# Start-up order of a pre-activation directional convolution: weight, tap and constant preparation split over separate semaphores

A Trainium2 kernel in raw Bass, reviewed for correctness before it was run.

## The reference

~~~python
import numpy as np
import jax
import jax.numpy as jnp
def _softmax(x, axis=-1):
    return jax.nn.softmax(x, axis=axis)
def _gelu(x):
    return jax.nn.gelu(x, approximate=True)
def _silu(x):
    return jax.nn.silu(x)
def _sigmoid(x):
    return jax.nn.sigmoid(x)
def _layernorm(x, axis=-1, eps=1e-5):
    m = jnp.mean(x, axis=axis, keepdims=True)
    v = jnp.var(x, axis=axis, keepdims=True)
    return (x - m) / jnp.sqrt(v + eps)
def _scatter_add(tgt, idx, src, axis=0):
    return tgt.at[idx].add(src)
def _segment_sum(src, seg, n):
    return jax.ops.segment_sum(src, seg, n)
kernel_name = 'mk_conv_preact_d1_conv_nchw256_efd0a5'
def setup_inputs(seed: int = 0):
    np.random.seed(seed)
    _w = jnp.asarray
    def _rec_inputs():
        import jax
        import jax.numpy as jnp
        _gk = jax.random.key(seed)
        x = -0.0003957 + 1 * jax.random.normal(jax.random.fold_in(_gk, 1), (16, 256, 56, 56), jnp.float32)
        return x
    x = _rec_inputs()
    def _L0_conv_setup():
        import jax, jax.numpy as jnp
        import numpy as np
        OFFSETS8 = ((0, 1), (0, -1), (1, 0), (-1, 0), (1, 1), (1, -1), (-1, 1), (-1, -1))
        DIRS = 8
        key = jax.random.key(seed)
        k1, k2, k3, k4 = jax.random.split(key, 4)
        B, C, H, W = (16, 256, 56, 56)
        x = jax.random.normal(k1, (B, C, H, W), dtype=jnp.float32)
        dw_weight = jax.random.normal(k2, (C, 1, 3, 3), dtype=jnp.float32) * 0.1
        pw_weight = jax.random.normal(k3, (DIRS * C, C), dtype=jnp.float32) * 0.05
        pw_bias = jax.random.normal(k4, (DIRS * C,), dtype=jnp.float32) * 0.01
        return {'x': x, 'dw_weight': dw_weight, 'pw_weight': pw_weight, 'pw_bias': pw_bias}
    _L0_conv_all = _L0_conv_setup()
    _L0_conv_in = {k: v for k, v in _L0_conv_all.items() if k in ('dw_weight', 'pw_weight', 'pw_bias', )}
    del _L0_conv_all
    return {
        "x": x,
        "L0_conv_dw_weight": _L0_conv_in["dw_weight"],
        "L0_conv_pw_weight": _L0_conv_in["pw_weight"],
        "L0_conv_pw_bias": _L0_conv_in["pw_bias"],
    }
def reference(x, L0_conv_dw_weight, L0_conv_pw_weight, L0_conv_pw_bias):
    import jax
    import jax.numpy as jnp
    def _L0_conv_ref(x, dw_weight, pw_weight, pw_bias):
        import jax, jax.numpy as jnp
        import numpy as np
        OFFSETS8 = ((0, 1), (0, -1), (1, 0), (-1, 0), (1, 1), (1, -1), (-1, 1), (-1, -1))
        DIRS = 8
        B, C, H, W = x.shape
        h = jax.lax.conv_general_dilated(x, dw_weight, window_strides=(1, 1), padding=((1, 1), (1, 1)), dimension_numbers=('NCHW', 'OIHW', 'NCHW'), feature_group_count=C)
        h = jax.nn.gelu(h, approximate=False)
        maps = jnp.einsum('bchw,oc->bohw', h, pw_weight) + pw_bias[None, :, None, None]
        maps = maps.reshape(B, DIRS, C, H, W)
        out = jnp.zeros_like(x)
        for i, (dx, dy) in enumerate(OFFSETS8):
            diff = jnp.roll(x, shift=(dy, dx), axis=(-2, -1)) - x
            out = out + maps[:, i] * diff
        return out
    def _gn(v, G=32, eps=1e-5):
        B_, C_, H_, W_ = v.shape
        g = v.reshape(B_, G, C_ // G, H_, W_)
        m = jnp.mean(g, axis=(2, 3, 4), keepdims=True)
        s = jnp.var(g, axis=(2, 3, 4), keepdims=True)
        return ((g - m) / jnp.sqrt(s + eps)).reshape(v.shape)
    def _ln_c(v, eps=1e-6):
        m = jnp.mean(v, axis=1, keepdims=True)
        s = jnp.var(v, axis=1, keepdims=True)
        return (v - m) / jnp.sqrt(s + eps)
    def _ln_t(v, eps=1e-5):
        m = jnp.mean(v, axis=-1, keepdims=True)
        s = jnp.var(v, axis=-1, keepdims=True)
        return (v - m) / jnp.sqrt(s + eps)
    def _to_tokens(v):
        B_, C_, H_, W_ = v.shape
        return v.reshape(B_, C_, H_ * W_).transpose(0, 2, 1)
    def _from_tokens(t, like):
        B_, C_, H_, W_ = like.shape
        return t.transpose(0, 2, 1).reshape(B_, C_, H_, W_)
    x = x + _L0_conv_ref(_gn(x), L0_conv_dw_weight, L0_conv_pw_weight, L0_conv_pw_bias)
    return x
_drawn_inputs = setup_inputs
def setup_inputs(seed=0):
    import zlib
    import numpy as np
    out = dict(_drawn_inputs(seed))
    spreads = {}
    factors = {}
    for name, (base, spread) in spreads.items():
        noise = np.random.default_rng([zlib.crc32(name.encode()), seed]).standard_normal(out[name].shape)
        drawn = base * np.exp(spread * noise) if base else spread * noise
        out[name] = jnp.asarray(drawn.astype(out[name].dtype))
    for name, factor in factors.items():
        out[name] = (out[name] * factor).astype(out[name].dtype)
    return out
~~~

## The kernel before

This version passed the check below.

~~~python
import concourse.bass as bass
from concourse import mybir
from contextlib import ExitStack
def preact_directional_conv(nc, x, pw_t, pw_b, dw, out):
    F32, F32R = mybir.dt.float32, mybir.dt.float32r
    ALU, ACT, AX = mybir.AluOpType, mybir.ActivationFunctionType, mybir.AxisListType
    P = 128
    B, C, H, W = x.shape
    HALVES = C // P
    DIRS = 8
    ROWS = 8
    TILES = H // ROWS
    PX = ROWS * W
    HP, WP = H + 2, W + 2
    TR = ROWS + 2
    PLANE = HP * WP
    GROUP = 8
    EPS = 1e-5
    STEPS = 2 * TILES
    BODIES = B // 2
    BANK = 512
    E3 = (ROWS + 1) * WP
    E1 = ROWS * WP
    PAIRS = ((0, 1, 1, WP), (2, 3, 3, 1), (4, 7, 0, WP + 1), (6, 5, 2, WP - 1))
    NP = len(PAIRS)
    TAPS_PE = ((0, 1, 2, 3), (0, 1, 2, 3))
    TAPS_DVE = tuple(tuple(t for t in range(9) if t not in pe) for pe in TAPS_PE)
    ND = max(len(t) for t in TAPS_PE)
    def taps_before(n, g):
        return n * (len(TAPS_DVE[0]) + len(TAPS_DVE[1])) + sum(len(t) for t in TAPS_DVE[:g])
    PAIRS_BODY = STEPS * HALVES * NP
    GROUPS = [q % 3 for q in range(PAIRS_BODY - 1)] + [1]
    def last_user(q):
        p = q - 1
        while GROUPS[p % PAIRS_BODY] != GROUPS[q]:
            p -= 1
        return p
    x_src = x.rearrange("b (g p) h w -> b g p h w", p=P)
    out_dst = out.rearrange("b (g p) h w -> b p g (h w)", p=P)
    ctx = ExitStack()
    with ctx:
        def sb(name, shape, dt=F32):
            return ctx.enter_context(nc.sbuf_tensor(name, shape, dt))
        def sem(name):
            return ctx.enter_context(nc.semaphore(name))
        def window(base, dims):
            return bass.AP(base.tensor, base.offset, [list(base.ap[0])] + [list(d) for d in dims])
        GUARD = 2
        xpad_t = [sb(f"xpad{i}", [P, GUARD + HALVES * PLANE]) for i in range(2)]
        xpad = [t[:, GUARD:].rearrange("p (g r c) -> p g r c", g=HALVES, c=WP) for t in xpad_t]
        xn = [sb(f"xn{i}", [P, HALVES, TR, WP]) for i in range(2)]
        xhi = [sb(f"xhi{i}", [P, HALVES, TR, WP], F32R) for i in range(2)]
        xlo = [sb(f"xlo{i}", [P, HALVES, TR, WP], F32R) for i in range(2)]
        hid = [sb(f"hid{i}", [P, HALVES, PX]) for i in range(2)]
        hhi = [sb(f"hhi{i}", [P, HALVES, PX], F32R) for i in range(2)]
        hlo = [sb(f"hlo{i}", [P, HALVES, PX], F32R) for i in range(2)]
        ediff = [sb(f"ediff{i}", [P, 3 * E3 + E1]) for i in range(2)]
        acc = [sb(f"acc{i}", [P, 2, PX]) for i in range(2)]
        outb = [sb(f"outb{i}", [P, HALVES, PX]) for i in range(2)]
        w_raw = xpad_t[1][:, 0:HALVES * DIRS * C].rearrange("p (k m) -> p k m", k=HALVES)
        w_hi = sb("w_hi", [P, HALVES, DIRS * C], F32R)
        w_lo = sb("w_lo", [P, HALVES, DIRS * C], F32R)
        dw_f = sb("dw_f", [P, HALVES, 9])
        dw_hi = sb("dw_hi", [P, HALVES, 9], F32R)
        dw_lo = sb("dw_lo", [P, HALVES, 9])
        diag_hi = sb("diag_hi", [P, HALVES, ND, P], F32R)
        diag_lo = sb("diag_lo", [P, HALVES, ND, P], F32R)
        ident = sb("ident", [P, P])
        pb_f = sb("pb_f", [P, HALVES, DIRS])
        zeros = sb("zeros", [P, HALVES, 1, WP])
        neg_half = sb("neg_half", [P, HALVES])
        bn = sb("bn", [P, HALVES, TILES, 6])
        moments = sb("moments", [P, 32])
        mom_t = sb("mom_t", [P, 32])
        sums = sb("sums", [P, 4])
        mean_t = sb("mean_t", [P, 32])
        dev_t = sb("dev_t", [P, 32])
        devs_t = sb("devs_t", [P, 32])
        mean_b = sb("mean_b", [P, 32])
        devs_b = sb("devs_b", [P, 32])
        var_eps = sb("var_eps", [P, HALVES])
        neg_mean = sb("neg_mean", [P, HALVES])
        rstd = [sb(f"rstd{i}", [P, HALVES]) for i in range(2)]
        shift = [sb(f"shift{i}", [P, HALVES]) for i in range(2)]
        bias = [sb(f"bias{i}", [P, HALVES, DIRS]) for i in range(2)]
        psum = ctx.enter_context(nc.psum_tensor("psum", [P, 8, BANK], F32))
        def conv_bank(g):
            return psum[:, g, 0:PX]
        def maps(q):
            b = 2 + 2 * GROUPS[q % PAIRS_BODY]
            return psum[:, b:b + 2, 0:PX]
        weights_in = sem("weights_in")
        x_in = [sem(f"x_in{i}") for i in range(2)]
        out_sent = [sem(f"out_sent{i}") for i in range(2)]
        consts = sem("consts")
        split = sem("split")
        stat = sem("stat")
        scales = sem("scales")
        wraps = sem("wraps")
        xn_s = sem("xn_s")
        xhi_s = sem("xhi_s")
        xlo_s = sem("xlo_s")
        conv_s = sem("conv_s")
        tap_s = sem("tap_s")
        gelu_s = sem("gelu_s")
        hhi_s = sem("hhi_s")
        hlo_s = sem("hlo_s")
        ediff_s = sem("ediff_s")
        maps_s = sem("maps_s")
        biased_s = sem("biased_s")
        prod_s = sem("prod_s")
        acc_s = sem("acc_s")
        fold_s = sem("fold_s")
        final_s = sem("final_s")
        PROD0, ACC0, FINAL0 = NP, NP - 1, HALVES
        STAT = HALVES * TILES + 13
        CONSTS_FIRST, CONSTS = 5, 8
        block = ctx.enter_context(nc.Block())
        def loop(engine, body):
            with engine.Fori(0, BODIES - 1) as i:
                body(i * STEPS, i * 2, False)
            body((BODIES - 1) * STEPS, (BODIES - 1) * 2, True)
        @block.sync
        def _(sp):
            def load_image(b, par):
                for g in range(HALVES):
                    sp.dma_start(xpad[par][:, g, 1:H + 1, 1:W + 1], x_src[b, g]).then_inc(x_in[par], 16)
            load_image(0, 0)
            sp.dma_start(dw_f[:], dw.rearrange("(g p) t -> p g t", p=P)).then_inc(weights_in, 16)
            sp.dma_start(pb_f[:], pw_b).then_inc(weights_in, 16)
            sp.dma_start(w_raw, pw_t.rearrange("(k p) m -> p k m", p=P)).then_inc(weights_in, 16)
            sp.wait_ge(split, 2)
            def body(n0, b0, last):
                for nl in range(STEPS):
                    t, par = nl % TILES, (nl // TILES) % 2
                    if t == 0 and not (last and nl):
                        sp.wait_ge(final_s, n0 * 2 + nl * 2 + FINAL0)
                        load_image(b0 + par + 1, 1 - par)
                    sp.wait_ge(final_s, n0 * 2 + (nl * 2 + 2 + FINAL0))
                    sp.dma_start(out_dst[b0 + par, :, :, t * PX:(t + 1) * PX],
                                 outb[nl % 2][:]).then_inc(out_sent[nl % 2], 16)
            loop(sp, body)
            for par in range(2):
                sp.wait_ge(out_sent[par], 16 * B * TILES // 2)
        @block.gpsimd
        def _(pool):
            nc.gpsimd.memset(ident[:], 0.0).then_inc(consts, 1)
            pool.wait_ge(consts, 1)
            nc.gpsimd.affine_select(out=ident[:], in_=ident[:], compare_op=ALU.not_equal, fill=1.0, base=0,
                                    pattern=[[-1, P]], channel_multiplier=1).then_inc(consts, 1)
            nc.gpsimd.memset(neg_half[:], -0.5).then_inc(consts, 1)
            nc.gpsimd.memset(zeros[:], 0.0).then_inc(consts, 1)
            nc.gpsimd.memset(moments[:], 0.0).then_inc(consts, 1)
            nc.gpsimd.memset(xpad_t[0][:, 0:GUARD], 0.0).then_inc(consts, 1)
            for par in range(2):
                nc.gpsimd.memset(xn[par][:], 0.0).then_inc(consts, 1)
            pool.wait_ge(split, 2)
            nc.gpsimd.memset(xpad_t[1][:, 0:GUARD], 0.0).then_inc(consts, 1)
            pool.sem_inc(final_s, FINAL0)
            def norm_scales(j, par):
                pool.wait_ge(stat, j * STAT + STAT)
                nc.gpsimd.tensor_tensor(rstd[par][:], var_eps[:], neg_half[:], ALU.pow).then_inc(scales, 1)
                pool.wait_ge(scales, j * 3 + 1)
                nc.gpsimd.tensor_tensor(shift[par][:], neg_mean[:], rstd[par][:], ALU.mult).then_inc(scales, 1)
                nc.gpsimd.tensor_tensor(bias[par][:], pb_f[:], window(rstd[par][:], [[1, HALVES], [0, DIRS]]),
                                        ALU.mult).then_inc(scales, 1)
            def split_x(n, nl):
                par = nl % 2
                pool.wait_ge(xhi_s, n + 1)
                nc.gpsimd.tensor_tensor(xlo[par][:], xn[par][:], xhi[par][:].bitcast(F32),
                                        ALU.subtract).then_inc(xlo_s, 1)
            def split_h(n, nl):
                par = nl % 2
                pool.wait_ge(hhi_s, n + 1)
                nc.gpsimd.tensor_tensor(hlo[par][:], hid[par][:], hhi[par][:].bitcast(F32),
                                        ALU.subtract).then_inc(hlo_s, 1)
            def differences(n, nl, b, g):
                t, par = nl % TILES, (nl // TILES) % 2
                top = GUARD + g * PLANE + t * ROWS * WP
                above = xpad_t[par][:, top - 1:top]
                center = xpad_t[par][:, top + WP:top + WP + 1]
                left = xpad_t[par][:, top + WP - 1:top + WP]
                if t == 0 and g == 0:
                    pool.wait_ge(wraps, b * 4 + 4)
                pool.wait_ge(prod_s, n * 2 * NP + (g * NP - NP + PROD0))
                nc.gpsimd.tensor_tensor(
                    window(ediff[g][:, 0:1], [[E3, 3], [1, E3]]), window(above, [[1, 3], [1, E3]]),
                    window(center, [[0, 3], [1, E3]]), ALU.subtract).then_inc(ediff_s, 1)
                nc.gpsimd.tensor_tensor(
                    ediff[g][:, 3 * E3:], window(left, [[1, E1]]), window(center, [[1, E1]]),
                    ALU.subtract).then_inc(ediff_s, 1)
            def finish(n, nl, g):
                t, par = nl % TILES, (nl // TILES) % 2
                if g == 0:
                    pool.wait_ge(out_sent[nl % 2], (n - nl) * 8 + 16 * (nl // 2))
                pool.wait_ge(acc_s, n * 2 * (NP - 1) + (g + 1) * (NP - 1) + ACC0)
                o = outb[nl % 2][:, g, :]
                nc.gpsimd.tensor_tensor(o, acc[g][:, 0, :], acc[g][:, 1, :], ALU.subtract).then_inc(fold_s, 1)
                pool.wait_ge(fold_s, n * 2 + g + 1)
                o = o.rearrange("p (r c) -> p r c", c=W)
                nc.gpsimd.tensor_tensor(o, o, xpad[par][:, g, t * ROWS + 1:(t + 1) * ROWS + 1, 1:W + 1],
                                        ALU.add).then_inc(final_s, 1)
            norm_scales(0, 0)
            split_x(0, 0)
            split_x(1, 1)
            differences(0, 0, 0, 0)
            split_h(0, 0)
            split_x(2, 2)
            def body(n0, b0, last):
                for nl in range(STEPS):
                    t, par, n = nl % TILES, nl // TILES, n0 + nl
                    for g in range(HALVES):
                        if g == 0:
                            differences(n, nl, b0 + par, 1)
                            if not (last and nl + 1 >= STEPS):
                                split_h(n + 1, nl + 1)
                        else:
                            if not (last and nl + 1 >= STEPS):
                                differences(n + 1, nl + 1, b0 + (nl + 1) // TILES, 0)
                            if not (last and nl + 3 >= STEPS):
                                split_x(n + 3, nl + 3)
                            if t == 3 and not (last and par):
                                norm_scales(b0 + par + 1, 1 - par)
                        finish(n, nl, g)
            loop(pool, body)
        @block.scalar
        def _(act):
            def wrap(b, par):
                act.wait_ge(x_in[par], (b - par) * 16 + 32)
                v = xpad[par]
                nc.scalar.copy(v[:, :, 1:H + 1, 0:1], v[:, :, 1:H + 1, W:W + 1]).then_inc(wraps, 1)
                nc.scalar.copy(v[:, :, 1:H + 1, W + 1:WP], v[:, :, 1:H + 1, 1:2]).then_inc(wraps, 1)
                act.wait_ge(wraps, b * 4 + 2)
                nc.scalar.copy(v[:, :, 0:1, :], v[:, :, H:H + 1, :]).then_inc(wraps, 1)
                nc.scalar.copy(v[:, :, H + 1:HP, :], v[:, :, 1:2, :]).then_inc(wraps, 1)
            def normalise(nl, b):
                t, par, ip = nl % TILES, nl % 2, (nl // TILES) % 2
                r0, r1 = (1 if t == 0 else 0), (TR - 1 if t == TILES - 1 else TR)
                if t == 0:
                    nc.scalar.copy(xn[par][:, :, 0:1, :], zeros[:]).then_inc(xn_s, 1)
                    act.wait_ge(scales, b * 3 + 3)
                if t == TILES - 1:
                    nc.scalar.copy(xn[par][:, :, TR - 1:TR, :], zeros[:]).then_inc(xn_s, 1)
                for g in range(HALVES):
                    nc.scalar.activation(
                        xn[par][:, g, r0:r1, 1:W + 1], xpad[ip][:, g, t * ROWS + r0:t * ROWS + r1, 1:W + 1],
                        ACT.Identity, bias=shift[ip][:, g:g + 1], scale=rstd[ip][:, g:g + 1]).then_inc(xn_s, 1)
            def split_x_hi(nl, b):
                t, par = nl % TILES, nl % 2
                act.wait_ge(xn_s, b * (2 * TILES + 2) + (2 * (t + 1) + 1 + (t == TILES - 1)))
                nc.scalar.copy(xhi[par][:], xn[par][:]).then_inc(xhi_s, 1)
            def gelu(n, nl, g):
                act.wait_ge(tap_s, taps_before(n, g + 1))
                nc.scalar.activation(hid[nl % 2][:, g, :], conv_bank(g), ACT.Gelu).then_inc(gelu_s, 1)
            def split_h_hi(n, nl):
                act.wait_ge(gelu_s, n * 2 + 2)
                nc.scalar.copy(hhi[nl % 2][:], hid[nl % 2][:]).then_inc(hhi_s, 1)
            def add_bias(n0, q, k):
                ip, g = (q // (2 * NP * TILES)) % 2, (q // NP) % 2
                for side in range(2):
                    d = PAIRS[k][side]
                    act.wait_ge(maps_s, n0 * (4 * NP) + (2 * q + side + 1))
                    m = maps(q)[:, side, :]
                    nc.scalar.activation(m, m, ACT.Identity, bias=bias[ip][:, g, d:d + 1],
                                         scale=rstd[ip][:, g:g + 1]).then_inc(biased_s, 1)
            wrap(0, 0)
            act.wait_ge(consts, CONSTS)
            normalise(0, 0)
            split_x_hi(0, 0)
            normalise(1, 0)
            split_x_hi(1, 0)
            gelu(0, 0, 0)
            gelu(0, 0, 1)
            split_h_hi(0, 0)
            normalise(2, 0)
            split_x_hi(2, 0)
            gelu(1, 1, 0)
            def body(n0, b0, last):
                for nl in range(STEPS):
                    t, par, n = nl % TILES, nl // TILES, n0 + nl
                    more = lambda k: not (last and nl + k >= STEPS)
                    b3 = b0 + (nl + 3) // TILES
                    q = nl * 2 * NP
                    add_bias(n0, q, 0)
                    if more(1):
                        gelu(n + 1, nl + 1, 1)
                    add_bias(n0, q + 1, 1)
                    if more(1):
                        split_h_hi(n + 1, nl + 1)
                    add_bias(n0, q + 2, 2)
                    if more(3):
                        normalise(nl + 3, b3)
                    add_bias(n0, q + 3, 3)
                    if more(3):
                        split_x_hi(nl + 3, b3)
                    add_bias(n0, q + 4, 0)
                    if more(2):
                        gelu(n + 2, nl + 2, 0)
                    add_bias(n0, q + 5, 1)
                    if t == 2 and not (last and par):
                        wrap(b0 + par + 1, 1 - par)
                    add_bias(n0, q + 6, 2)
                    add_bias(n0, q + 7, 3)
            loop(act, body)
        @block.vector
        def _(dve):
            def image_stats(b, par, first, count):
                for c in range(first, first + count):
                    g, t = divmod(c, TILES)
                    if c == 0:
                        dve.wait_ge(x_in[par], (b - par) * 16 + 32)
                    nc.vector.bn_stats(bn[:, g, t, :], xpad[par][:, g, 1 + t * ROWS:1 + (t + 1) * ROWS, 1:W + 1]
                                       ).then_inc(stat, 1)
            def group_stats(b):
                done = [HALVES * TILES]
                def then(ins):
                    ins.then_inc(stat, 1)
                    done[0] += 1
                def wait():
                    dve.wait_ge(stat, b * STAT + done[0])
                by8 = lambda v: v.rearrange("p (a e) -> p a e", e=GROUP)
                wide = lambda v: window(v, [[1, 32 // GROUP], [0, GROUP]])
                wait()
                for g in range(HALVES):
                    then(nc.vector.bn_aggr(moments[:, 2 * g:2 * g + 2], bn[:, g, :, :].rearrange("p t s -> p (t s)")))
                wait()
                then(nc.vector.transpose(mom_t[:], moments[:]))
                wait()
                then(nc.vector.reduce_sum(sums[:], by8(mom_t[:]), axis=AX.X))
                wait()
                then(nc.vector.tensor_scalar(by8(mean_t[:]), wide(sums[:]), 1.0 / GROUP, None, ALU.mult))
                wait()
                then(nc.vector.tensor_tensor(dev_t[:], mom_t[:], mean_t[:], ALU.subtract))
                wait()
                then(nc.vector.tensor_tensor(dev_t[:], dev_t[:], dev_t[:], ALU.mult))
                wait()
                then(nc.vector.reduce_sum(sums[:], by8(dev_t[:]), axis=AX.X))
                wait()
                then(nc.vector.tensor_scalar(by8(devs_t[:]), wide(sums[:]), 1.0 / GROUP, None, ALU.mult))
                wait()
                then(nc.vector.transpose(mean_b[:], mean_t[:]))
                then(nc.vector.transpose(devs_b[:], devs_t[:]))
                wait()
                then(nc.vector.scalar_tensor_tensor(var_eps[:], mean_b[:, 1:4:2], EPS, devs_b[:, 0:3:2],
                                                    ALU.add, ALU.add))
                then(nc.vector.tensor_scalar(neg_mean[:], mean_b[:, 0:3:2], -1.0, None, ALU.mult))
            def multiply(n0, q, k):
                m, g = q // NP, (q // NP) % 2
                if k == 0:
                    dve.wait_ge(ediff_s, n0 * 4 + (2 * m + 2))
                    dve.wait_ge(final_s, n0 * 2 + (m - 1 + FINAL0))
                dve.wait_ge(biased_s, n0 * (4 * NP) + (2 * q + 2))
                _, _, e, step = PAIRS[k]
                diff = window(ediff[g][:, e * E3 + 1:e * E3 + 2], [[step, 2], [WP, ROWS], [1, W]])
                a = maps(q).rearrange("p s (r c) -> p s r c", c=W)
                to = acc[g][:].rearrange("p s (r c) -> p s r c", c=W) if k == 0 else a
                nc.vector.tensor_tensor(to, a, diff, ALU.mult).then_inc(prod_s, 1)
            def accumulate(n0, q, k):
                m, g = q // NP, (q // NP) % 2
                dve.wait_ge(prod_s, n0 * (2 * NP) + (q + 1 + PROD0))
                if k > 1:
                    dve.wait_ge(acc_s, n0 * 2 * (NP - 1) + (m * (NP - 1) + k - 1 + ACC0))
                nc.vector.tensor_tensor(acc[g][:], maps(q), acc[g][:], ALU.add).then_inc(acc_s, 1)
            def tap(n, nl, g, j):
                if j >= len(TAPS_DVE[g]):
                    return
                ky, kx = divmod(TAPS_DVE[g][j], 3)
                if j == 0:
                    dve.wait_ge(conv_s, n * 2 + (g + 1))
                else:
                    dve.wait_ge(tap_s, taps_before(n, g) + j)
                bank = conv_bank(g).rearrange("p (r c) -> p r c", c=W)
                nc.vector.scalar_tensor_tensor(
                    bank, xn[nl % 2][:, g, ky:ky + ROWS, kx:kx + W], dw_f[:, g, TAPS_DVE[g][j]:TAPS_DVE[g][j] + 1],
                    bank, ALU.mult, ALU.add).then_inc(tap_s, 1)
            dve.wait_ge(consts, CONSTS_FIRST)
            image_stats(0, 0, 0, HALVES * TILES)
            group_stats(0)
            dve.wait_ge(weights_in, 48)
            nc.vector.tensor_copy(w_hi[:], w_raw).then_inc(split, 1)
            dve.wait_ge(split, 1)
            nc.vector.tensor_tensor(w_lo[:], w_raw, w_hi[:].bitcast(F32), ALU.subtract).then_inc(split, 1)
            nc.vector.tensor_copy(dw_hi[:], dw_f[:]).then_inc(split, 1)
            dve.wait_ge(split, 3)
            nc.vector.tensor_tensor(dw_lo[:], dw_f[:], dw_hi[:].bitcast(F32), ALU.subtract).then_inc(split, 1)
            dve.wait_ge(split, 4)
            for g in range(HALVES):
                for j, t in enumerate(TAPS_PE[g]):
                    for diag, w in ((diag_hi, dw_hi[:].bitcast(F32)), (diag_lo, dw_lo[:])):
                        nc.vector.tensor_scalar(diag[:, g, j, :], ident[:], w[:, g, t:t + 1], None,
                                                ALU.mult).then_inc(split, 1)
            dve.sem_inc(prod_s, PROD0)
            dve.sem_inc(acc_s, ACC0)
            for n in range(2):
                for g in range(HALVES):
                    for j in range(9):
                        tap(n, n, g, j)
            MEASURE = {(1, 1): 3, (2, 0): 4, (2, 1): 4, (3, 0): 3}
            def body(n0, b0, last):
                for nl in range(STEPS):
                    t, par, n = nl % TILES, nl // TILES, n0 + nl
                    first = 0
                    for g in range(HALVES):
                        q = (nl * 2 + g) * NP
                        taps = not (last and nl + 2 >= STEPS)
                        def beside(j):
                            if taps:
                                tap(n + 2, nl + 2, g, j)
                        measure = MEASURE.get((t, g), 0) if not (last and par) else 0
                        done = sum(v for k, v in MEASURE.items() if k < (t, g))
                        multiply(n0, q, 0)
                        if measure:
                            image_stats(b0 + par + 1, 1 - par, done, measure)
                        multiply(n0, q + 1, 1)
                        beside(0)
                        accumulate(n0, q + 1, 1)
                        beside(1)
                        multiply(n0, q + 2, 2)
                        beside(2)
                        accumulate(n0, q + 2, 2)
                        beside(3)
                        multiply(n0, q + 3, 3)
                        beside(4)
                        accumulate(n0, q + 3, 3)
                        for j in range(5, 9):
                            beside(j)
                        if (t, g) == (3, 0) and not (last and par):
                            group_stats(b0 + par + 1)
            loop(dve, body)
        @block.tensor
        def _(pe):
            def conv(n, nl, g):
                par, bank = nl % 2, conv_bank(g)
                pe.wait_ge(xhi_s, n + 1)
                if not (isinstance(n, int) and n == 0):
                    pe.wait_ge(gelu_s, n * 2 + (g - 1))
                def products(diag, xs, start, stop):
                    for j, t in enumerate(TAPS_PE[g]):
                        ky, kx = divmod(t, 3)
                        last = nc.tensor.matmul(bank, diag[:, g, j, :], xs[par][:, g, ky:ky + ROWS, kx:kx + W],
                                                start=start and j == 0, stop=stop and j == len(TAPS_PE[g]) - 1)
                    return last
                products(diag_hi, xhi, True, False)
                products(diag_lo, xhi, False, False)
                pe.wait_ge(xlo_s, n + 1)
                products(diag_hi, xlo, False, True).then_inc(conv_s, 1)
            def pointwise(n0, n, nl, q, k):
                par, g = nl % 2, (q // NP) % 2
                p = last_user(q)
                if p % NP == 0:
                    pe.wait_ge(prod_s, n0 * (2 * NP) + (p + 1 + PROD0))
                else:
                    pe.wait_ge(acc_s, n0 * 2 * (NP - 1) + ((p // NP) * (NP - 1) + p % NP + ACC0))
                if g == 0 and k == 0:
                    pe.wait_ge(hhi_s, n + 1)
                for side in range(2):
                    col = PAIRS[k][side] * C + g * P
                    steps = [(w, hhi, kk) for kk in range(HALVES) for w in (w_hi, w_lo)]
                    steps += [(w_hi, hlo, kk) for kk in range(HALVES)]
                    for s, (w, h, kk) in enumerate(steps):
                        if g == 0 and k == 0 and side == 0 and s == 2 * HALVES:
                            pe.wait_ge(hlo_s, n + 1)
                        last = nc.tensor.matmul(maps(q)[:, side, :], w[:, kk, col:col + P], h[par][:, kk, :],
                                                start=s == 0, stop=s == len(steps) - 1)
                    last.then_inc(maps_s, 1)
            pe.wait_ge(split, 4 + 2 * sum(len(t) for t in TAPS_PE))
            for n in range(2):
                for g in range(HALVES):
                    conv(n, n, g)
            def body(n0, b0, last):
                for nl in range(STEPS):
                    n = n0 + nl
                    for g in range(HALVES):
                        q = (nl * 2 + g) * NP
                        pointwise(n0, n, nl, q, 0)
                        if not (last and nl + 2 >= STEPS):
                            conv(n + 2, nl + 2, g)
                        for k in range(1, NP):
                            pointwise(n0, n, nl, q + k, k)
            loop(pe, body)
def kernel(x, L0_conv_dw_weight, L0_conv_pw_weight, L0_conv_pw_bias):
    import numpy as np
    import concourse.bacc as bacc
    from concourse.bass_utils import run_bass_kernel_spmd
    x = np.ascontiguousarray(x)
    arrays = {
        "x": x,
        "pw_t": np.ascontiguousarray(np.asarray(L0_conv_pw_weight).T),
        "pw_b": np.ascontiguousarray(np.asarray(L0_conv_pw_bias).reshape(8, -1, 128).transpose(2, 1, 0)),
        "dw": np.ascontiguousarray(L0_conv_dw_weight).reshape(x.shape[1], 9),
    }
    nc = bacc.Bacc("TRN2", target_bir_lowering=False, num_devices=1)
    args = {k: nc.dram_tensor(k, a.shape, mybir.dt.from_np(a.dtype), kind="ExternalInput").ap()
            for k, a in arrays.items()}
    out = nc.dram_tensor("out", x.shape, mybir.dt.float32, kind="ExternalOutput").ap()
    preact_directional_conv(nc, out=out, **args)
    r = run_bass_kernel_spmd(nc, [arrays], core_ids=[0])
    return r.results[0]["out"]
~~~

## The change

The start-up is rearranged so that the tap diagonals and the first convolutions no longer wait for the 2 MB-class pointwise weight load and its high/low split. The small loads get `small_in` and the tap split gets `taps_split`. VectorE zeroes the unused columns of `moments` itself instead of waiting for GpSimd. GpSimd runs `norm_scales`, the first two `split_x` calls and the first `differences` before it waits for the weights and clears the second image buffer's guard. TensorE waits for the pointwise weights only after its two warm-up convolutions.

~~~diff
--- before.py
+++ after.py
@@ -89,12 +89,14 @@
         def maps(q):
             b = 2 + 2 * GROUPS[q % PAIRS_BODY]
             return psum[:, b:b + 2, 0:PX]
         weights_in = sem("weights_in")
+        small_in = sem("small_in")
         x_in = [sem(f"x_in{i}") for i in range(2)]
         out_sent = [sem(f"out_sent{i}") for i in range(2)]
         consts = sem("consts")
         split = sem("split")
+        taps_split = sem("taps_split")
         stat = sem("stat")
         scales = sem("scales")
         wraps = sem("wraps")
         xn_s = sem("xn_s")
@@ -112,10 +114,10 @@
         acc_s = sem("acc_s")
         fold_s = sem("fold_s")
         final_s = sem("final_s")
         PROD0, ACC0, FINAL0 = NP, NP - 1, HALVES
-        STAT = HALVES * TILES + 13
-        CONSTS_FIRST, CONSTS = 5, 8
+        STAT = HALVES * TILES + 14
+        CONSTS = 7
         block = ctx.enter_context(nc.Block())
         def loop(engine, body):
             with engine.Fori(0, BODIES - 1) as i:
                 body(i * STEPS, i * 2, False)
@@ -125,10 +127,10 @@
             def load_image(b, par):
                 for g in range(HALVES):
                     sp.dma_start(xpad[par][:, g, 1:H + 1, 1:W + 1], x_src[b, g]).then_inc(x_in[par], 16)
             load_image(0, 0)
-            sp.dma_start(dw_f[:], dw.rearrange("(g p) t -> p g t", p=P)).then_inc(weights_in, 16)
-            sp.dma_start(pb_f[:], pw_b).then_inc(weights_in, 16)
+            sp.dma_start(dw_f[:], dw.rearrange("(g p) t -> p g t", p=P)).then_inc(small_in, 16)
+            sp.dma_start(pb_f[:], pw_b).then_inc(small_in, 16)
             sp.dma_start(w_raw, pw_t.rearrange("(k p) m -> p k m", p=P)).then_inc(weights_in, 16)
             sp.wait_ge(split, 2)
             def body(n0, b0, last):
                 for nl in range(STEPS):
@@ -149,14 +151,11 @@
             nc.gpsimd.affine_select(out=ident[:], in_=ident[:], compare_op=ALU.not_equal, fill=1.0, base=0,
                                     pattern=[[-1, P]], channel_multiplier=1).then_inc(consts, 1)
             nc.gpsimd.memset(neg_half[:], -0.5).then_inc(consts, 1)
             nc.gpsimd.memset(zeros[:], 0.0).then_inc(consts, 1)
-            nc.gpsimd.memset(moments[:], 0.0).then_inc(consts, 1)
             nc.gpsimd.memset(xpad_t[0][:, 0:GUARD], 0.0).then_inc(consts, 1)
             for par in range(2):
                 nc.gpsimd.memset(xn[par][:], 0.0).then_inc(consts, 1)
-            pool.wait_ge(split, 2)
-            nc.gpsimd.memset(xpad_t[1][:, 0:GUARD], 0.0).then_inc(consts, 1)
             pool.sem_inc(final_s, FINAL0)
             def norm_scales(j, par):
                 pool.wait_ge(stat, j * STAT + STAT)
                 nc.gpsimd.tensor_tensor(rstd[par][:], var_eps[:], neg_half[:], ALU.pow).then_inc(scales, 1)
@@ -199,12 +198,17 @@
                 pool.wait_ge(fold_s, n * 2 + g + 1)
                 o = o.rearrange("p (r c) -> p r c", c=W)
                 nc.gpsimd.tensor_tensor(o, o, xpad[par][:, g, t * ROWS + 1:(t + 1) * ROWS + 1, 1:W + 1],
                                         ALU.add).then_inc(final_s, 1)
+            pool.wait_ge(consts, CONSTS)
+            pool.wait_ge(small_in, 32)
             norm_scales(0, 0)
             split_x(0, 0)
             split_x(1, 1)
             differences(0, 0, 0, 0)
+            pool.wait_ge(split, 2)
+            nc.gpsimd.memset(xpad_t[1][:, 0:GUARD], 0.0).then_inc(consts, 1)
+            pool.wait_ge(consts, CONSTS + 1)
             split_h(0, 0)
             split_x(2, 2)
             def body(n0, b0, last):
                 for nl in range(STEPS):
@@ -320,8 +324,9 @@
                     dve.wait_ge(stat, b * STAT + done[0])
                 by8 = lambda v: v.rearrange("p (a e) -> p a e", e=GROUP)
                 wide = lambda v: window(v, [[1, 32 // GROUP], [0, GROUP]])
                 wait()
+                then(nc.vector.memset(moments[:, 2 * HALVES:], 0.0))
                 for g in range(HALVES):
                     then(nc.vector.bn_aggr(moments[:, 2 * g:2 * g + 2], bn[:, g, :, :].rearrange("p t s -> p (t s)")))
                 wait()
                 then(nc.vector.transpose(mom_t[:], moments[:]))
@@ -372,24 +377,25 @@
                 bank = conv_bank(g).rearrange("p (r c) -> p r c", c=W)
                 nc.vector.scalar_tensor_tensor(
                     bank, xn[nl % 2][:, g, ky:ky + ROWS, kx:kx + W], dw_f[:, g, TAPS_DVE[g][j]:TAPS_DVE[g][j] + 1],
                     bank, ALU.mult, ALU.add).then_inc(tap_s, 1)
-            dve.wait_ge(consts, CONSTS_FIRST)
             image_stats(0, 0, 0, HALVES * TILES)
             group_stats(0)
-            dve.wait_ge(weights_in, 48)
-            nc.vector.tensor_copy(w_hi[:], w_raw).then_inc(split, 1)
-            dve.wait_ge(split, 1)
-            nc.vector.tensor_tensor(w_lo[:], w_raw, w_hi[:].bitcast(F32), ALU.subtract).then_inc(split, 1)
-            nc.vector.tensor_copy(dw_hi[:], dw_f[:]).then_inc(split, 1)
-            dve.wait_ge(split, 3)
-            nc.vector.tensor_tensor(dw_lo[:], dw_f[:], dw_hi[:].bitcast(F32), ALU.subtract).then_inc(split, 1)
-            dve.wait_ge(split, 4)
+            dve.wait_ge(small_in, 32)
+            nc.vector.tensor_copy(dw_hi[:], dw_f[:]).then_inc(taps_split, 1)
+            dve.wait_ge(taps_split, 1)
+            nc.vector.tensor_tensor(dw_lo[:], dw_f[:], dw_hi[:].bitcast(F32), ALU.subtract).then_inc(taps_split, 1)
+            dve.wait_ge(taps_split, 2)
+            dve.wait_ge(consts, 2)
             for g in range(HALVES):
                 for j, t in enumerate(TAPS_PE[g]):
                     for diag, w in ((diag_hi, dw_hi[:].bitcast(F32)), (diag_lo, dw_lo[:])):
                         nc.vector.tensor_scalar(diag[:, g, j, :], ident[:], w[:, g, t:t + 1], None,
-                                                ALU.mult).then_inc(split, 1)
+                                                ALU.mult).then_inc(taps_split, 1)
+            dve.wait_ge(weights_in, 16)
+            nc.vector.tensor_copy(w_hi[:], w_raw).then_inc(split, 1)
+            dve.wait_ge(split, 1)
+            nc.vector.tensor_tensor(w_lo[:], w_raw, w_hi[:].bitcast(F32), ALU.subtract).then_inc(split, 1)
             dve.sem_inc(prod_s, PROD0)
             dve.sem_inc(acc_s, ACC0)
             for n in range(2):
                 for g in range(HALVES):
@@ -462,12 +468,13 @@
                             pe.wait_ge(hlo_s, n + 1)
                         last = nc.tensor.matmul(maps(q)[:, side, :], w[:, kk, col:col + P], h[par][:, kk, :],
                                                 start=s == 0, stop=s == len(steps) - 1)
                     last.then_inc(maps_s, 1)
-            pe.wait_ge(split, 4 + 2 * sum(len(t) for t in TAPS_PE))
+            pe.wait_ge(taps_split, 2 + 2 * sum(len(t) for t in TAPS_PE))
             for n in range(2):
                 for g in range(HALVES):
                     conv(n, n, g)
+            pe.wait_ge(split, 2)
             def body(n0, b0, last):
                 for nl in range(STEPS):
                     n = n0 + nl
                     for g in range(HALVES):
~~~

## The check

The check is the build for the chip, then a run in the instruction-level simulator with its race detector on. The run must end, and the outputs must be finite and agree with the reference within bounds. The ways it can end:

A. it passes
B. a data race: two accesses to the same memory (SBUF, PSUM or DRAM) that nothing orders, a PSUM bank conflict among them
C. a semaphore race: a wait that different increments can meet, or an increment or clear that is not ordered with a wait and can change what the wait sees
D. deadlock or hang: instructions wait on each other for ever, whether the build finds the cycle, the simulator stops, or the run times out
E. NaN or inf turns up in an output or on the way
F. wrong values: finite, but they differ from the reference by more than the check allows
G. a read of memory that was never written or still holds another tile's data, or an access out of bounds
H. the build refuses the kernel: no space, an operand or instruction that the hardware rules do not allow, or a check of the builder such as low-precision accumulation
I. the chip stops the program with an error

## The review, before the run

The steady-state loops differ only by the `memset` in `group_stats`. The risk therefore lies in orderings the old prologue waits gave for free, and in the recounted constants.

**Counts.**
- `consts`: ident memset 1, affine_select 2, neg_half 3, zeros 4, guard of `xpad_t[0]` 5, two `xn` memsets 7. `CONSTS = 7` is right, and the later guard memset makes 8, which is what `CONSTS + 1` awaits.
- `stat`: `HALVES * TILES` = 14. In `group_stats`, memset 1, bn_aggr 3, transpose 4, reduce 5, scale 6, subtract 7, square 8, reduce 9, scale 10, two transposes 12, var_eps 13, neg_mean 14. So `STAT` = 28 matches. `done[0]` advances inside `then`, so the internal waits follow.
- `taps_split`: dw_hi 1, dw_lo 2, then 2 halves × 4 taps × 2 = 16, total 18. TensorE waits for 2 + 2·8 = 18.
- `split`: now only w_hi and w_lo, total 2. SP, GpSimd and TensorE all wait for 2.
- `small_in`: two DMAs, waited at the full 32. `weights_in`: one DMA, waited at 16. No wait takes a partial DMA count.

**Orderings that lost an old wait.**
- `ident`: VectorE now has `dve.wait_ge(consts, 2)` before the diagonals. Later GpSimd increments follow without a wait, but all come from one engine in order. The old wait at 5 had the same form.
- `neg_half` and the guard of `xpad_t[0]`: GpSimd now waits for its own `consts` at 7 before `norm_scales`. This replaces the old path through VectorE and `stat`.
- `pb_f`: it was covered by `split`; now `pool.wait_ge(small_in, 32)` covers it. `dw_f` is covered by VectorE's own wait.
- `moments`: columns 4 to 31 are zeroed by VectorE and columns 0 to 3 written by `bn_aggr`. The `wait()` at 17 precedes the transpose. On later images the first `wait()` also covers the previous image's transpose, so there is no WAR hazard and no unwritten read.
- `w_hi`, `w_lo`: `pe.wait_ge(split, 2)` stands before the first `pointwise`. The warm-up `conv` calls read only the diagonals, `xhi` and `xlo`.
- Halo columns of `xn`: ACT waits for `consts` 7 before `normalise`. VectorE taps follow through `xhi_s` and `conv_s`.

**Least trusted place: `xpad_t[1]`, which doubles as `w_raw`.** `w_raw` is columns 0 to 4095, including the guard. SP still has `sp.wait_ge(split, 2)` before loading image 1, so both VectorE reads are finished. ACT's `wrap(1, 1)` waits for `x_in[1]`, which follows from that load.

`pool.sem_inc(final_s, FINAL0)` now fires before the guard memset, so the image load can overlap that memset. The load starts at column 2 + 58 + 1 = 61 and the memset covers 0 and 1, so they are disjoint. The wrap writes start at column 2. Only GpSimd reads the guard, after its wait at 8. VectorE's use of the initial `final_s` credit carries no data from that memset.

**Deadlock.** GpSimd's block on `split` needs VectorE to reach `w_lo`. Before that VectorE needs only `x_in[0]`, `small_in`, `consts` 2 and `weights_in`, all independent of the blocked GpSimd code. The first convolutions need `xlo_s` 1 and 2, and both `split_x` calls precede the block. `split_h(0, 0)` and `split_x(2, 2)` come after it, and VectorE's warm-up taps do not need them. `differences(0, 0, 0, 0)` waits for `prod_s` ≥ 0, so it needs no credit. `pointwise` at q = 0 waits for `prod_s` ≥ 1, met by the sem_inc of 4.

**PSUM.** Conv banks 0 and 1 still pass by `conv_s`, `tap_s` and `gelu_s`. Maps use banks 2 to 7, untouched by the change. An earlier TensorE start meets no other PSUM user.

**Numerics, shapes, build.** The values computed are identical. The new memset is fp32 [128, 28] in SBUF. Two more semaphores bring the kernel to 27 of the 256 on the core, of which some are reserved. No reference to `CONSTS_FIRST` remains.

Chances: A 91%, B 3%, C 2%, D 1%, E 0.5%, F 1%, G 0.5%, H 1%, I 0%.

Forecast: A

## The result

The version passed the check.

## An earlier try

An earlier version of this change failed with a data race:

~~~text
RaceCondition: Single-core race (core 0)
READ(neg_half) without proper synchronization with prior op WRITE(neg_half) which is Pool instruction #8, but this READ is only synchronized with Pool instructions through #5.
Prior Instruction I-247 :  PL Memset out=[dt.float32@neg_half_set:[[2, 128], [1, 2]]] mode=Const constant=3204448256  update:S[consts]++1
Current Instruction I-256 :  PL TensorTensor wait:S[stat]>=28 out=[dt.float32@rstd0_set:[[2, 128], [1, 2]]] in=[dt.float32@var_eps_set:[[2, 128], [1, 2]], dt.float32@neg_half_set:[[2, 128], [1, 2]]] op=AluOpType.pow  update:S[scales]++1
~~~

From that version to this one:

~~~diff
--- before.py
+++ after.py
@@ -90,10 +90,12 @@
             b = 2 + 2 * GROUPS[q % PAIRS_BODY]
             return psum[:, b:b + 2, 0:PX]
         weights_in = sem("weights_in")
+        small_in = sem("small_in")
         x_in = [sem(f"x_in{i}") for i in range(2)]
         out_sent = [sem(f"out_sent{i}") for i in range(2)]
         consts = sem("consts")
         split = sem("split")
+        taps_split = sem("taps_split")
         stat = sem("stat")
         scales = sem("scales")
         wraps = sem("wraps")
@@ -126,8 +128,8 @@
                 for g in range(HALVES):
                     sp.dma_start(xpad[par][:, g, 1:H + 1, 1:W + 1], x_src[b, g]).then_inc(x_in[par], 16)
             load_image(0, 0)
-            sp.dma_start(dw_f[:], dw.rearrange("(g p) t -> p g t", p=P)).then_inc(weights_in, 16)
-            sp.dma_start(pb_f[:], pw_b).then_inc(weights_in, 16)
+            sp.dma_start(dw_f[:], dw.rearrange("(g p) t -> p g t", p=P)).then_inc(small_in, 16)
+            sp.dma_start(pb_f[:], pw_b).then_inc(small_in, 16)
             sp.dma_start(w_raw, pw_t.rearrange("(k p) m -> p k m", p=P)).then_inc(weights_in, 16)
             sp.wait_ge(split, 2)
             def body(n0, b0, last):
@@ -153,8 +155,6 @@
             nc.gpsimd.memset(xpad_t[0][:, 0:GUARD], 0.0).then_inc(consts, 1)
             for par in range(2):
                 nc.gpsimd.memset(xn[par][:], 0.0).then_inc(consts, 1)
-            pool.wait_ge(split, 2)
-            nc.gpsimd.memset(xpad_t[1][:, 0:GUARD], 0.0).then_inc(consts, 1)
             pool.sem_inc(final_s, FINAL0)
             def norm_scales(j, par):
                 pool.wait_ge(stat, j * STAT + STAT)
@@ -199,10 +199,15 @@
                 o = o.rearrange("p (r c) -> p r c", c=W)
                 nc.gpsimd.tensor_tensor(o, o, xpad[par][:, g, t * ROWS + 1:(t + 1) * ROWS + 1, 1:W + 1],
                                         ALU.add).then_inc(final_s, 1)
+            pool.wait_ge(consts, CONSTS)
+            pool.wait_ge(small_in, 32)
             norm_scales(0, 0)
             split_x(0, 0)
             split_x(1, 1)
             differences(0, 0, 0, 0)
+            pool.wait_ge(split, 2)
+            nc.gpsimd.memset(xpad_t[1][:, 0:GUARD], 0.0).then_inc(consts, 1)
+            pool.wait_ge(consts, CONSTS + 1)
             split_h(0, 0)
             split_x(2, 2)
             def body(n0, b0, last):
@@ -375,20 +380,21 @@
                     bank, ALU.mult, ALU.add).then_inc(tap_s, 1)
             image_stats(0, 0, 0, HALVES * TILES)
             group_stats(0)
-            dve.wait_ge(weights_in, 48)
-            nc.vector.tensor_copy(w_hi[:], w_raw).then_inc(split, 1)
-            dve.wait_ge(split, 1)
-            nc.vector.tensor_tensor(w_lo[:], w_raw, w_hi[:].bitcast(F32), ALU.subtract).then_inc(split, 1)
-            nc.vector.tensor_copy(dw_hi[:], dw_f[:]).then_inc(split, 1)
-            dve.wait_ge(split, 3)
-            nc.vector.tensor_tensor(dw_lo[:], dw_f[:], dw_hi[:].bitcast(F32), ALU.subtract).then_inc(split, 1)
-            dve.wait_ge(split, 4)
+            dve.wait_ge(small_in, 32)
+            nc.vector.tensor_copy(dw_hi[:], dw_f[:]).then_inc(taps_split, 1)
+            dve.wait_ge(taps_split, 1)
+            nc.vector.tensor_tensor(dw_lo[:], dw_f[:], dw_hi[:].bitcast(F32), ALU.subtract).then_inc(taps_split, 1)
+            dve.wait_ge(taps_split, 2)
             dve.wait_ge(consts, 2)
             for g in range(HALVES):
                 for j, t in enumerate(TAPS_PE[g]):
                     for diag, w in ((diag_hi, dw_hi[:].bitcast(F32)), (diag_lo, dw_lo[:])):
                         nc.vector.tensor_scalar(diag[:, g, j, :], ident[:], w[:, g, t:t + 1], None,
-                                                ALU.mult).then_inc(split, 1)
+                                                ALU.mult).then_inc(taps_split, 1)
+            dve.wait_ge(weights_in, 16)
+            nc.vector.tensor_copy(w_hi[:], w_raw).then_inc(split, 1)
+            dve.wait_ge(split, 1)
+            nc.vector.tensor_tensor(w_lo[:], w_raw, w_hi[:].bitcast(F32), ALU.subtract).then_inc(split, 1)
             dve.sem_inc(prod_s, PROD0)
             dve.sem_inc(acc_s, ACC0)
             for n in range(2):
@@ -463,10 +469,11 @@
                         last = nc.tensor.matmul(maps(q)[:, side, :], w[:, kk, col:col + P], h[par][:, kk, :],
                                                 start=s == 0, stop=s == len(steps) - 1)
                     last.then_inc(maps_s, 1)
-            pe.wait_ge(split, 4 + 2 * sum(len(t) for t in TAPS_PE))
+            pe.wait_ge(taps_split, 2 + 2 * sum(len(t) for t in TAPS_PE))
             for n in range(2):
                 for g in range(HALVES):
                     conv(n, n, g)
+            pe.wait_ge(split, 2)
             def body(n0, b0, last):
                 for nl in range(STEPS):
                     n = n0 + nl
~~~

## Which parts matter

Each of these was run through the same check:

- the change without its part at lines 116 to 130 (from `STAT = HALVES * TILES + 13`) of the kernel before: deadlocked ("DeadlockException: Deadlock detected! / simulate(): machine quiescent with 19 timeline(s) still parked — deadlock: /   core 0 I-10144: parked on DeviceAcquire { device: Engine { engine: Activation, component: WAIT_STAGE }, role: OTHER, parts: DeviceParts { mask: 65535, mode: 0 } }")
- the change without its part at lines 391 to 470 (from `ALU.mult).then_inc(split, 1)`) of the kernel before: failed with a data race ("RaceCondition: Single-core race (core 0) / WRITE(xpad1) without proper synchronization with prior op WRITE(xpad1) that updates weights_in to 16, but this WRITE only waited on weights_in >= 0. Both are SDMA packets (numbered per (queue, engine) ring, over the whole run, in the order their producers registered them): prior is packets on HWDGE queue of SP (qSPDynamicHW) engines 0,1,2,3,4,5,6,7,8,9,10,11,12,13,14,15 (#4 on engine 0); current is packets on HWDGE queue of SP (qSPDynamicHW) engines 0,1,2,3,4,5,6,7,8,9,10,11,12,13,14,15 (#5 on engine 0): same ri")

## Why

The change removes waits that ordered more than their own operands, so each removed path needs a replacement.

**`neg_half`, decided by the earlier try.** In the kernel before, VectorE ran `dve.wait_ge(consts, CONSTS_FIRST)` ahead of `image_stats`. GpSimd's wait on `stat` therefore also covered the third `consts` increment, the `neg_half` memset.

The earlier try had already dropped that wait. Its remaining `dve.wait_ge(consts, 2)` stands after `group_stats`, so no `stat` increment carries it, and 2 would not reach the third increment anyway. GpSimd's only earlier wait on `consts` was for 1. The detector reported `READ(neg_half)` against the GpSimd memset of the same tile, although both run on one engine.

This version puts `pool.wait_ge(consts, CONSTS)` before `norm_scales(0, 0)`. With `CONSTS = 7` it covers `neg_half`, the first guard and both `xn` memsets. Program order on GpSimd would not have been enough for the detector.

**`xpad_t[1]`, which doubles as `w_raw`.** SP issues the weight load, then `sp.wait_ge(split, 2)`, then the load of image 1 into bytes that overlap it. `split` is now incremented only by the `w_hi` copy and the `w_lo` subtraction, both after `dve.wait_ge(weights_in, 16)`. Reaching 2 means that the weight load has landed and both reads are finished.

In the run without the part at lines 391 to 470, the diagonal products still incremented `split` and the weight split was absent. Two diagonal products satisfied SP, and the image load raced with the weight load: `this WRITE only waited on weights_in >= 0`. Since the taps are now prepared first, tap increments on `split` would let SP pass at 2 before the weights are split.

**Counts.** Seven `consts` increments precede GpSimd's wait, and the guard memset of `xpad_t[1]` is the eighth, awaited as `CONSTS + 1`. `STAT` is 14 plus 14, since `group_stats` gained a memset. `taps_split` is 2 plus 16, and TensorE waits for 18.

The run without lines 116 to 130 deadlocked, and two slips in it each suffice. `CONSTS` stays 8, so GpSimd waits for an increment that stands later in its own order. Also, nothing increments `small_in`, so `dve.wait_ge(small_in, 32)` never passes. The run does not separate the two, and the unchanged `STAT` in it shows nothing by itself.

**`pb_f`.** It used to be covered by `split`, which followed all three weight loads. `norm_scales` now runs before the `split` wait, so `pool.wait_ge(small_in, 32)` must cover it. Removing only that line was not run.

**`moments`.** VectorE zeroes columns 4 to 31, `bn_aggr` writes 0 to 3, and `wait()` stands before the transpose. On later images the first `wait()` asks for a count beyond the previous image's transpose.

**Progress.** From GpSimd the warm-up `conv` calls need `xlo_s` at 1 and 2, and the first two `split_x` calls precede GpSimd's `split` wait. The calls of step 1 also wait on `gelu_s`, hence on VectorE's taps of step 0, which stand after `w_lo`; so they still follow the weight load. Before `w_lo`, VectorE needs from other engines and DMAs only `x_in[0]`, `small_in`, `consts` at 2 and `weights_in`.

**Not settled.** Dropping `dve.wait_ge(consts, 2)`, `pe.wait_ge(split, 2)` or `pool.wait_ge(consts, CONSTS + 1)` singly was not run. No run shows that start-up became shorter.

## On a chip

The pass gives no time on a chip. By the Trainium skill's SBUF page, a VectorE instruction with two SBUF inputs and a GpSimd instruction that reads SBUF block one another, so the GpSimd work now placed beside VectorE's start-up may save less than the order suggests. Nothing shown measures it.

## The review in hindsight

The forecast was right. The step that decided it was listing the orderings that had lost an old wait and naming what replaced each. The line on `neg_half` ("This replaces the old path through VectorE and `stat`") is exactly the place where the earlier try raced, and the review found the wait that closes it.

It named `xpad_t[1]` as the least trusted place, and the run without lines 391 to 470 did race there. Its sentence that `split` is "now only w_hi and w_lo, total 2" names part of the reason the full version does not: both increments also stand after `dve.wait_ge(weights_in, 16)`. The count of seven `consts` increments before GpSimd's wait agrees with the run that kept 8 and deadlocked, though nothing incremented `small_in` there. One detail is off, and nothing turns on it: in the kernel before, the guard of `xpad_t[0]` was the sixth `consts` increment, above VectorE's wait at 5, so its old path to GpSimd ran through ACT's wait at 8 and `xhi_s`, not through `stat`.

## What to carry to other kernels

When a wait is removed to start work earlier, list everything it ordered, including what reached other engines through later semaphores, and name what now orders each item. An engine reading what it wrote itself still needs a wait or an explicit drain: the GpSimd read of `neg_half` after its own memset was reported as a race. When a semaphore is divided, recount who increments each part, because a stray producer can let a wait pass early and a total that is too high can wait for an increment behind the wait itself.
